# A change to a kernel

A Trainium2 kernel in raw Bass. Each change is traced through the code before it is run; then its result is given, and at the end why.

## The inputs

From the reference program:

~~~python
kernel_name = 'mk_adj_resnorm_d4_adj_r2_5aa681'
~~~

The reference program's inputs, by name, type and shape:

~~~text
x: float32 [16, 512, 128]
adj: float32 [16, 512, 512]
L0_gnn_weight: float32 [128, 128]
L0_gnn_bias: float32 [128]
L1_gnn_W1: float32 [5, 128, 256]
L1_gnn_b1: float32 [5, 256]
L1_gnn_W2: float32 [5, 256, 128]
L1_gnn_b2: float32 [5, 128]
L1_gnn_fusion_w: float32 [5]
L2_gnn_W_w: float32 [128, 128]
L2_gnn_W_b: float32 [128]
L2_gnn_a_w: float32 [256]
L2_gnn_a_b: float32 [1]
L3_gnn_w_se: float32 [3, 128]
L3_gnn_b_se: float32 [3]
L3_gnn_conv1_w: float32 [128, 128, 1]
L3_gnn_bn1_g: float32 [128]
L3_gnn_bn1_b: float32 [128]
L3_gnn_bn1_m: float32 [128]
L3_gnn_bn1_v: float32 [128]
L3_gnn_conv2_w: float32 [128, 128, 17]
L3_gnn_bn2_g: float32 [128]
L3_gnn_bn2_b: float32 [128]
L3_gnn_bn2_m: float32 [128]
L3_gnn_bn2_v: float32 [128]
L3_gnn_w_msg: float32 [128, 128]
L3_gnn_b_msg: float32 [128]
L3_gnn_w_ih: float32 [384, 256]
L3_gnn_b_ih: float32 [384]
L3_gnn_w_hh: float32 [384, 128]
L3_gnn_b_hh: float32 [384]
~~~

## The kernel

This version passes the check below. Parts that the changes do not touch are left out, as marked.

~~~python
import concourse.bass as bass
from concourse import mybir
from contextlib import ExitStack
B, N, D = 16, 512, 128
NC = N // 128
HID = 256
GROUPS = [[(0, 25)], [(0, 9)], [(0, 1), (9, 15)], [(6, 9), (12, 15)], [(3, 6), (9, 12)]]
NG = len(GROUPS)
NODES = 25
PT, PJ = 3, 5
NT = PT + 1
R = PJ * NODES
SUB = 15
NU = R + (NG - 1) * PJ * SUB
SPAN = [(g[0][0], g[-1][1]) for g in GROUPS]
TAPS = 17
PAD = TAPS // 2
EVEN, ODD = TAPS // 2 + 1, TAPS // 2
HALF = N // 2
# ... lines 20 to 25 left out
A1, A2, WB, G1, BB1, M1, V1, G2, BB2, M2, V2, BIH, BHH, HB = 0, 1, 2, 3, 4, 5, 6, 7, 8, 9, 10, 11, 14, 17
NROWS = HB + NG * HID // 128
# ... lines 28 to 31 left out
def network_kernel(nc, a, out):
# ... lines 33 to 36 left out
    X = mybir.AxisListType.X
    ctx = ExitStack()
    with ctx:
# ... lines 40 to 45 left out
        def f(ap):
            return ap.bitcast(f32)
# ... lines 48 to 50 left out
        bank = low + [pair[:, 0, :], pair[:, 1, :], ctx.enter_context(nc.psum_tensor("bank7", [128, 512], f32))]
# ... lines 52 to 55 left out
        AG_BANK = bank[5]
# ... lines 57 to 59 left out
        ident = sb("ident", [128, 128])
        ones = sb("ones", [128, 128])
# ... lines 62 to 71 left out
        msg_bias = sb("msg_bias", [64, NC, D], f32r)
        ones_r = sb("ones_r", [64, 128], f32r)
        cols = sb("cols", [128, NROWS])
        bn_scale = sb("bn_scale", [128, 2])
# ... lines 76 to 79 left out
        adj_nat = [sb(f"adj_nat{i}", [128, NC, N]) for i in range(2)]
        x_nat = [sb(f"x_nat{i}", [128, NC, D]) for i in range(2)]
# ... lines 82 to 86 left out
        x_hi = sb("x_hi", [128, NC, D], f32r)
        x_lo = sb("x_lo", [128, NC, D], f32r)
        x1 = sb("x1", [128, NC, D])
        x2 = sb("x2", [128, NC, D])
        y3 = sb("y3", [128, NC, D])
        agg_sb = sb("agg_sb", [128, N])
# ... lines 93 to 96 left out
        x3 = sb("x3", [128, NC, D])
        st = [sb(f"st{i}", [128, NC, 6]) for i in range(4)]
        mv = [sb(f"mv{i}", [128, NC, 2]) for i in range(4)]
        ve = [sb(f"ve{i}", [128, NC]) for i in range(4)]
        rs = [sb(f"rs{i}", [128, NC]) for i in range(4)]
        aT = [sb(f"aT{i}", [128, NC, N]) for i in range(2)]
        first = ExitStack()
# ... lines 104 to 112 stand in the diff
        nat_c2 = xt[0][:, :, :, :].rearrange("p j c d -> p (j c d)")[:, 0:D * TAPS].rearrange("p (i k) -> p i k", k=TAPS)
        nat_sum = xt[1][:, :, :, :].rearrange("p j c d -> p (j c d)")[:, 0:D * ODD].rearrange("p (i k) -> p i k", k=ODD)
        aPT = [early(f"aPT{i}", [128, NC, R]) for i in range(2)]
        TTs = early("TTs", [128, PT, R])
        xP = early("xP", [128, PT, D])
        x1P = early("x1P", [128, PT, D])
        A5 = early("A5", [128, NT, NG, R])
        U = A5[:, 0:PT].rearrange("p t g n -> p t (g n)")[:, :, 0:NU]
        nadjT = early("nadjT", [128, NT, NG, R])
        U0 = early("U0", [128, NG, NODES])
        hT0 = early("hT0", [128, 2 * NG, NODES])
        red0 = early("red0", [128, D])
        hw1 = early("hw1", [128, NG, HID])
        hw2 = early("hw2", [128, NG, 2, D])
# ... lines 127 to 134 left out
        nat_se = early("nat_se", [128, 128])
        nat_c1 = early("nat_c1", [128, 128])
        abc = early("abc", [128, 2, 128])
        msg_bias_f = early("msg_bias_f", [64, NC, D])
        vrows = early("vrows", [32, 128])
        fw = early("fw", [128, 4, NG])
# ... lines 141 to 143 left out
        deg = early("deg", [128, 4, NT * NG])
# ... lines 145 to 147 left out
        mvP = early("mvP", [128, PT, 2])
        veP = early("veP", [128, PT])
        rsP = early("rsP", [128, PT])
# ... lines 151 to 172 left out
        base = sb("base", [128, 2, HALF])
# ... lines 174 to 182 left out
        def hold(eng, s, count):
            if not (isinstance(count, int) and count <= 0):
                eng.wait_ge(s, count)
                eng.nop(nofuse=True)
# ... lines 187 to 206 left out
        def ch(c):
            return slice(c * 128, (c + 1) * 128)
        def bc(ap, n):
            return ap.unsqueeze(1).to_broadcast([ap.shape[0], n, ap.shape[-1]])
        def spread(ap, n):
            return ap.unsqueeze(2).to_broadcast([ap.shape[0], ap.shape[-1], n])
# ... lines 213 to 216 left out
        x_in, adj_in, f_in = sems("x_in", 2), sems("adj_in", 2), sems("f_in", 2)
        fused_out = sem("fused_out")
        pe_aT, ac_aT, dv_aTlo = sems("pe_aT", NC), sems("ac_aT", NC), sems("dv_aTlo", NC)
        ac_xhi, dv_xlo, po_xb = sem("ac_xhi"), sem("dv_xlo"), sem("po_xb")
        pe_agg1, ac_agg1, pe_out0, dv_y1 = sem("pe_agg1"), sem("ac_agg1"), sem("pe_out0"), sem("dv_y1")
        dv_st, dv_mv, dv_ve, po_rs = sems("dv_st", 4), sems("dv_mv", 4), sems("dv_ve", 4), sems("po_rs", 4)
# ... lines 223 to 227 left out
        pe_out2, dv_q0, dv_q1, dv_dq, dv_y3, dv_x3 = [sem(n) for n in (
            "pe_out2", "dv_q0", "dv_q1", "dv_dq", "dv_y3", "dv_x3")]
        before = []
        def ready(names):
# ... lines 232 to 239 stand in the diff
        q_wps, q_whi, q_wlo = ready("q_wps q_whi q_wlo")
        q_fuse, q_fe, q_own, q_x1c, q_nP, q_aThi = ready("q_fuse q_fe q_own q_x1c q_nP q_aThi")
        q_aP, q_aPT, q_TT, q_TTs, q_o = ready("q_aP q_aPT q_TT q_TTs q_o")
        q_xPb, q_rsP = ready("q_xPb q_rsP")
        q_A1, q_A5, q_dg1, q_dg2, q_dgz, q_dgp, q_dgi, q_B, q_BT, q_nT = ready("q_A1 q_A5 q_dg1 q_dg2 q_dgz q_dgp q_dgi q_B q_BT q_nT")
        q_U0, q_U0s, q_hid0, q_S0, q_S0s, q_o0 = ready("q_U0 q_U0s q_hid0 q_S0 q_S0s q_o0")
        q_U, q_Us, q_hid, q_hT, q_S2, q_S2s, q_o2, q_ob, q_fu = ready("q_U q_Us q_hid q_hT q_S2 q_S2s q_o2 q_ob q_fu")
        blocks = ([nat_w1[:, :], nat_ww[:, 1, :], nat_se[:, :]], [nat_se[:, :], nat_c1[:, :]]
                  + [nat_ih[:, g, h, :] for g in range(3) for h in range(2)] + [nat_hh[:, g, :] for g in range(3)]
# ... lines 249 to 255 stand in the diff
            if i < TAPS:
                return TAP + 2 * (i - EVEN) + 1
            return TAP + TAPS - 1 if i == TAPS + EVEN - 1 else SUMTAP + i - TAPS
        with nc.Block() as block:
            @block.sync
# ... lines 261 to 272 stand in the diff
                    sp.dma_start(xt[t][:, :, :, :].rearrange("p j c d -> p j (c d)"),
# ... lines 274 to 285 stand in the diff
                x_tile(1)
                x_tile(2)
                for j in range(PJ):
                    sp.dma_start(xP[NODES * j:NODES * (j + 1), :, :],
                                 a["x"][1:B].rearrange(five, j=PJ)[j, 0:NODES]).then_inc(q_xP, 16)
# ... lines 291 to 298 left out
                sp.wait_ge(q_zero, 2)
                for row in (0, 32):
                    for c in range(NC):
                        sp.dma_start(msg_bias_f[row:row + 1, c, :], a["L3_gnn_b_msg"].unsqueeze(0)).then_inc(q_mbf, 16)
            @block.gpsimd
# ... lines 304 to 314 stand in the diff
                g.memset(msg_bias_f[:, :, :], 0.0).then_inc(q_zero, 1)
                pool.wait_ge(q_ident, 1)
                pool.wait_ge(q_zero, 2)
                g.tensor_copy(plainT[:, 0, D:D + 1], ident[:, 0:1]).then_inc(q_unit, 1)
# ... lines 319 to 340 left out
            def _(act):
# ... lines 342 to 351 left out
                def copy_rows(t):
                    act.wait_ge(q_aP, t + 1)
                    if t > 1:
                        act.wait_ge(q_TT, t - 1)
                    s.activation(aPT[t % 2][:, :, :], bank[4 if t == 0 else 7][:, 0:NC * R].rearrange(
# ... lines 357 to 363 stand in the diff
                def relu_hidden(gi):
                    for h in range(2):
# ... lines 366 to 368 left out
                        lo, hi = SPAN[gi]
# ... lines 370 to 378 left out
                def round_weights(k):
                    act.wait_ge(q_wps, k + 2)
                    w_bank = W_BANK[k + 1]
                    if k < 0:
                        s.activation(wseT[:, :], w_bank[:, 256:259], ACT.Identity)
                        s.activation(plainT[:, :, 0:D], w_bank[:, 0:256].rearrange("p (a b) -> p a b", a=2),
                                     ACT.Identity).then_inc(q_whi, 1)
                    else:
                        s.activation(w_hi[:, 4 * k:4 * k + 4, :], w_bank[:, :].rearrange("p (a b) -> p a b", a=4),
                                     ACT.Identity).then_inc(q_whi, 1)
                act.wait_ge(x_in[0], 16)
                s.activation(x_hi[:, :, :], x_nat[0][:, :, :], ACT.Identity).then_inc(ac_xhi, 1)
# ... lines 391 to 452 stand in the diff
            def _(dve):
                v = nc.vector
                def rest_of_adjacency(mc):
                    dve.wait_ge(q_aThi, mc + 1)
                    v.tensor_tensor(aT_lo[:, mc, :], bank[mc][:, :], f(aT_hi[:, mc, :]), ALU.subtract).then_inc(dv_aTlo[mc], 1)
                def degrees(rows_, lo, hi, k):
                    d = deg[0:rows_, :, lo:hi]
                    dve.wait_ge(q_A5, k)
                    v.tensor_scalar(d[:, 1], d[:, 3], 0.0, None, ALU.is_equal).then_inc(q_dg1, 1)
                    dve.wait_ge(q_dg1, k)
                    v.tensor_tensor(d[:, 0], d[:, 3], d[:, 1], ALU.add).then_inc(q_dg2, 1)
                    v.tensor_scalar(d[:, 1], d[:, 1], -1.0, 1.0, ALU.mult, ALU.add).then_inc(q_dgz, 1)
                def inverse_degrees(rows_, lo, hi, k):
                    dve.wait_ge(q_dgz, k)
                    dve.wait_ge(q_dgp, k)
# ... lines 468 to 473 stand in the diff
                                    spread(deg[0:R, 3, NG * t:NG * t + 4], R), ALU.mult).then_inc(q_nT, 1)
                def rest_of_weights(k):
                    if k >= 0:
                        dve.wait_ge(q_whi, k + 2)
                        v.tensor_tensor(w_lo[:, 4 * k:4 * k + 4, :], W_BANK[k + 1][:, :].rearrange("p (a b) -> p a b", a=4),
                                        f(w_hi[:, 4 * k:4 * k + 4, :]), ALU.subtract).then_inc(q_wlo, 1)
# ... lines 480 to 503 left out
                def dot(j, c):
                    return v.tensor_tensor_reduce(prod[:, j, c, :], x2[:, c, :], v12[:, j, :], 1.0, 0.0,
                                                  ALU.mult, ALU.add, ef[:, j, c:c + 1])
                v.memset(CM, 0.0).then_inc(q_mask, 1)
                dve.wait_ge(q_mask, 1)
                for gi, spans in enumerate(GROUPS):
# ... lines 510 to 546 stand in the diff
                                ALU.add).then_inc(dv_y1, 1)
                hold(dve, dv_y1, 1)
                first_statistics(0, lambda c: x1[:, c, :])
# ... lines 550 to 560 stand in the diff
                for c in range(1, NC):
# ... lines 562 to 577 stand in the diff
                dve.wait_ge(q_fe, 1)
                v.reduce_sum(fmx[:, 1:2], fw[:, 2, :], X).then_inc(q_fuse, 1)
                dve.wait_ge(q_fuse, 3)
                v.reciprocal(fmx[:, 2:3], fmx[:, 1:2]).then_inc(q_fuse, 1)
# ... lines 582 to 584 left out
                v.scalar_tensor_tensor(hb2[0:R, :, :], hb2[0:R, :, :], -1.0, spread(wm[0:R, :], D), ALU.mult,
                                       ALU.mult).then_inc(q_fuse, 1)
                dve.wait_ge(q_fuse, 6)
                v.reduce_sum(hsum[0:R, :], hb2[0:R, :, :].rearrange("p g d -> p d g"), X).then_inc(q_fuse, 1)
# ... lines 589 to 594 stand in the diff
                v.tensor_tensor(c12[:, 0:1], c12[:, 0:1], ab_col[:, :], ALU.add)
                hold(dve, dv_x1r, 1)
                for c in range(1, NC):
                    last = dot(1, c)
                last.then_inc(q_own, 1)
                dve.wait_ge(q_ww, 16 * 3)
# ... lines 601 to 609 stand in the diff
                for gi in range(NG):
                    o = bank[4][0:NODES, ch(gi)] if gi < 4 else bank[6][0:NODES, 0:D]
# ... lines 612 to 619 left out
                v.tensor_tensor(x1[0:NODES, 0, :], red0[0:NODES, :], fused_in[0][:, :], ALU.add).then_inc(dv_fused, 1)
                hold(dve, dv_fused, 1)
                v.bn_stats(st[1][:, 0, :], x1[:, 0, :]).then_inc(dv_st[1], 1)
                hold(dve, dv_st[1], 1)
# ... lines 624 to 631 stand in the diff
                hold(dve, dv_x2, 1)
                dot(1, 0).then_inc(dv_f, 1)
                hold(dve, ac_pf, 1)
                v.tensor_copy(x_hi[:, :, 0], pef[:, 1, :]).then_inc(dv_pfh, 1)
                dve.wait_ge(dv_pfh, 1)
                v.tensor_tensor(x_lo[:, :, 0], pef[:, 1, :], f(x_hi[:, :, 0]), ALU.subtract).then_inc(dv_pf, 1)
                for c in range(NC):
                    hold(dve, ac_xs[c], 1)
                    v.scalar_tensor_tensor(x_lo[:, c, 1:D], x2[:, c, 1:D], pef[:, 1, c:c + 1], f(x_hi[:, c, 1:D]),
                                           ALU.mult, ALU.subtract).then_inc(dv_xs[c], 1)
# ... lines 642 to 647 stand in the diff
                v.tensor_tensor(bn_bias[:, :], cols[:, M1:M2 + 1:M2 - M1], bn_scale[:, :], ALU.mult).then_inc(q_bns, 1)
                dve.wait_ge(q_bns, 2)
                v.tensor_tensor(bn_bias[:, :], cols[:, BB1:BB2 + 1:BB2 - BB1], bn_bias[:, :], ALU.subtract)
                v.tensor_tensor(gate_bias[:, 0:2], cols[:, BIH:BIH + 2], cols[:, BHH:BHH + 2], ALU.add).then_inc(q_gb, 1)
                dve.wait_ge(q_gb, 1)
                v.tensor_scalar(gate_bias[:, 0:2], gate_bias[:, 0:2], 0.5, None, ALU.mult)
                v.tensor_scalar(gate_bias[:, 2:3], cols[:, BHH + 2:BHH + 3], 0.5, None, ALU.mult).then_inc(q_gb, 1)
# ... lines 655 to 667 stand in the diff
                                ALU.add).then_inc(q_nP, 1)
                hold(dve, q_nP, 1)
                for t in range(PT):
                    last = v.bn_stats(stP[0:R, t, :], x1P[0:R, t, :])
                last.then_inc(q_nP, 1)
                hold(dve, q_nP, 2)
                for t in range(PT):
                    last = v.bn_aggr(mvP[0:R, t, :], stP[0:R, t, :])
# ... lines 676 to 681 stand in the diff
                                pef[:, 0, :].rearrange("p (b c) -> p b c", b=2), ALU.mult).then_inc(dv_q0, 1)
# ... lines 683 to 687 left out
                for c in range(NC):
# ... lines 689 to 725 stand in the diff
            @block.tensor
            def _(pe):
# ... lines 728 to 734 stand in the diff
                    last.then_inc(q_aP, 1)
                def block_rows(t):
                    pe.wait_ge(q_B, t + 1)
                    if t == 0:
                        for gi in range(NG):
                            last = t_.transpose(bank[6][0:NODES, NODES * gi:NODES * (gi + 1)],
                                                A5[0:NODES, 0, gi, 0:NODES], ident[0:NODES, 0:NODES])
                    else:
                        for mc in (t - 1, 3):
                            pe.wait_ge(ac_aT[mc], 1)
                        for gi in range(NG):
                            o = bank[t - 1][0:R, R * gi:R * (gi + 1)] if gi < 4 else bank[3][0:R, R * (t - 1):R * t]
                            last = t_.transpose(o, A5[0:R, t, gi, :], ident[0:R, 0:R])
                    last.then_inc(q_BT, 1)
                def own_sums(t, graphs):
                    pe.wait_ge(q_aPT, t + 1)
# ... lines 751 to 758 stand in the diff
                    pe.wait_ge(q_TTs, t + 1)
                    return t_.matmul(bank[7][0:R, ch(t)], TTs[:, t, :], w0[:, :], start=True, stop=True)
                def hidden(gi):
                    pe.wait_ge(q_Us, PT)
                    lo, hi = SPAN[gi]
# ... lines 764 to 789 left out
                def transpose_weights(k):
                    for i, w in enumerate(blocks[0] if k < 0 else blocks[1][4 * k:4 * k + 4]):
                        last = t_.transpose(W_BANK[k + 1][:, ch(i)], w, ident[:, :])
                    last.then_inc(q_wps, 1)
                def transpose_second(mc):
                    if mc > 1:
                        pe.wait_ge(dv_aTlo[mc - 2], 2)
                    for c in range(NC):
                        last = t_.transpose(AT_BANK[mc % 2][:, ch(c)], adj_nat[1][:, c, ch(mc)], ident[:, :])
                    last.then_inc(pe_aT[mc], 1)
                pe.wait_ge(q_ident, 1)
                pe.wait_ge(q_mask, 2)
                for gi in range(NG):
                    last = t_.transpose(bank[5 + gi // 4][0:R, R * (gi % 4):R * (gi % 4 + 1)], CM[0:R, gi, :], ident[0:R, 0:R])
                last.then_inc(q_mt, 1)
                pe.wait_ge(adj_in[0], 16)
                for mc in range(NC):
# ... lines 807 to 826 stand in the diff
                    last = t_.matmul(AG_BANK[:, ch(c)], agg_sb[:, ch(c)], w0[:, :], start=True, stop=True)
# ... lines 828 to 839 stand in the diff
                for j in range(2):
# ... lines 841 to 855 stand in the diff
                    o = bank[5][0:NODES, ch(gi)] if gi < 4 else bank[6][0:NODES, 0:D]
# ... lines 857 to 875 stand in the diff
                    pe.wait_ge(dv_xs[mc], 1)
# ... lines 877 to 907 stand in the diff
                for t in range(PT):
                    t_.matmul(bank[2 + t][:, 0:R], x1P[0:R, t, :], nadjT[0:R, t + 1, 0, :], start=True, stop=True)
# ... lines 910 to 926 stand in the diff
                pe.wait_ge(q_mb, 3)
                pe.wait_ge(q_wlo, NW // 4)
# ... lines 929 to 1468 left out
~~~

## The check

Each version is built for the chip and then run in the instruction-level simulator with its race detector on. The run must end, and the outputs must be finite and agree with the reference within bounds. A version can fail by a data race, a semaphore race, a deadlock, NaN or inf, wrong values, a read of memory that it has not written, or a refusal by the build. The simulator fills memory that was never written with NaN and refuses most reads of bytes that still belong to an earlier tile.

## Change 1, to the kernel above

~~~diff
--- before.py
+++ after.py
@@ -104,9 +104,11 @@
         def early(name, shape, dt=f32):
             return first.enter_context(nc.sbuf_tensor(name, shape, dt))
         flat1 = adj_nat[1][:, :, :].rearrange("p c m -> p (c m)")
-        A0 = flat1[:, 0:NT * R].rearrange("p (t n) -> p t n", t=NT)
-        CM = flat1[:, 512:512 + NG * R].rearrange("p (g n) -> p g n", g=NG)
-        GM = flat1[:, 1152:1152 + NG * R].rearrange("p (g n) -> p g n", g=NG)
+        CM = flat1[:, 0:NG * R].rearrange("p (g n) -> p g n", g=NG)
+        GM = flat1[:, 640:640 + NG * R].rearrange("p (g n) -> p g n", g=NG)
+        BD = flat1[:, 1280:1280 + R]
+        EY = flat1[:, 1408:1408 + NODES]
+        AB = flat1[:, 1440:1440 + NT * NODES].rearrange("p (t n) -> p t n", t=NT)
         adjP = aT[1][:, 0:PT, :]
         S0, tmp0 = prod[:, 0], prod[:, 1]
         xt = [early(f"xt{i}", [128, PJ, NC, D]) for i in range(PT)]
@@ -232,8 +234,8 @@
             made = [nc.alloc_semaphore(name=name) for name in names.split()]
             before.extend(made)
             return made
-        q_zero, q_ident, q_mask, q_mt, q_gm, q_unit = ready("q_zero q_ident q_mask q_mt q_gm q_unit")
-        q_cst, q_cst2, q_row, q_blk, q_adjP, q_xP, q_h, q_ww, q_wt, q_wc2, q_mbf = ready("q_cst q_cst2 q_row q_blk q_adjP q_xP q_h q_ww q_wt q_wc2 q_mbf")
+        q_zero, q_ident, q_bd, q_mask, q_mt, q_gm, q_unit = ready("q_zero q_ident q_bd q_mask q_mt q_gm q_unit")
+        q_cst, q_cst2, q_row, q_adjP, q_xP, q_h, q_ww, q_wt, q_wc2, q_mbf = ready("q_cst q_cst2 q_row q_adjP q_xP q_h q_ww q_wt q_wc2 q_mbf")
         q_xr = ready("q_xr0 q_xr1 q_xr2")
         q_cols, q_colsb, q_bnv, q_bnr, q_bns, q_sc1, q_sc2, q_sum = ready("q_cols q_colsb q_bnv q_bnr q_bns q_sc1 q_sc2 q_sum")
         q_abc, q_v, q_vsb, q_c12, q_gb, q_mb = ready("q_abc q_v q_vsb q_c12 q_gb q_mb")
@@ -249,7 +251,8 @@
                   + [nat_c2[:, :, k] for k in range(TAPS)] + [nat_sum[:, :, k] for k in range(ODD)])
         W_BANK = [bank[i] for i in (4, 1, 4, 6, 5, 0, 1, 6, 5, 0)]
         TT_BANK = [bank[4], bank[7], bank[0]]
-        LATE = [[4], [5], [6, 7], [8], []]
+        LATE = [[2], [3], [4, 5], [6, 7], [8]]
+        LATE_AT = [[2], [3], [], [], []]
         def tapblk(i):
             if i < EVEN:
                 return TAP + 2 * i
@@ -261,12 +264,7 @@
             def _(sp):
                 sp.dma_start(x_nat[0][:, :, :], x_v[0]).then_inc(x_in[0], 16)
                 sp.dma_start(adj_nat[0][:, :, :], adj_v[0]).then_inc(adj_in[0], 16)
-                sp.wait_ge(q_zero, 1)
                 rows = a["adj"][1:B].rearrange("(t j) n m -> j n t m", j=PJ)
-                sp.dma_start(A0[0:NODES, 0, 0:NODES], a["adj"][0, 0:NODES, 0:NODES]).then_inc(q_blk, 16)
-                for j in range(PJ):
-                    sp.dma_start(A0[NODES * j:NODES * (j + 1), 1:NT, NODES * j:NODES * (j + 1)],
-                                 rows[j, 0:NODES, :, 0:NODES]).then_inc(q_blk, 16)
                 for j in range(PJ):
                     sp.dma_start(adjP[NODES * j:NODES * (j + 1), :, :], rows[j, 0:NODES]).then_inc(q_adjP, 16)
                 def x_tile(t):
@@ -274,12 +272,13 @@
                                  a["x"][1 + PJ * t:1 + PJ * (t + 1)].rearrange("j (p c) d -> p j (c d)", p=128)).then_inc(q_xr[t], 16)
                 x_tile(0)
                 sp.dma_start(hw1[:, :, :], a["L1_gnn_W1"].rearrange("g i h -> i g h")).then_inc(q_h, 16)
-                sp.dma_start(hw2[:, :, :, :], a["L1_gnn_W2"].rearrange("g (h p) o -> p g h o", h=2)).then_inc(q_h, 16)
                 for dst, src in ((fw[:, 0, :], a["L1_gnn_fusion_w"].partition_broadcast(128)),
                                  (hb2[:, :, :], a["L1_gnn_b2"].partition_broadcast(128)),
                                  (ab_col[:, :], a["L2_gnn_a_b"].partition_broadcast(128)),
                                  (se_bias[:, :], a["L3_gnn_b_se"].partition_broadcast(128))):
                     sp.dma_start(dst, src).then_inc(q_cst2, 16)
+                sp.dma_start(hw2[:, :, :, :], a["L1_gnn_W2"].rearrange("g (h p) o -> p g h o", h=2)).then_inc(q_h, 16)
+                sp.wait_ge(q_zero, 1)
                 sp.dma_start(nat_ww[:, 0, :], a["L2_gnn_W_w"]).then_inc(q_ww, 16)
                 sp.dma_start(nat_ww[:, 1, :], a["L3_gnn_w_msg"]).then_inc(q_ww, 16)
                 sp.dma_start(nat_se[0:3, :], a["L3_gnn_w_se"]).then_inc(q_ww, 16)
@@ -304,11 +303,17 @@
             def _(pool):
                 g = nc.gpsimd
                 g.memset(ident[:, :], 0.0)
-                g.memset(nat_se[:, :], 0.0)
-                g.memset(A0, 0.0).then_inc(q_zero, 1)
+                g.memset(BD, 1.0)
+                g.memset(nat_se[:, :], 0.0).then_inc(q_zero, 1)
                 pool.wait_ge(q_zero, 1)
                 g.affine_select(out=ident[:, :], in_=ident[:, :], compare_op=ALU.not_equal, fill=1.0, base=0,
                                 pattern=[[-1, 128]], channel_multiplier=1).then_inc(q_ident, 1)
+                BD3 = BD[0:R].rearrange("p (j n) -> p j n", j=PJ)
+                g.affine_select(out=BD3, in_=BD3, compare_op=ALU.is_ge, fill=0.0, base=0,
+                                pattern=[[-NODES, PJ], [0, NODES]], channel_multiplier=1).then_inc(q_bd, 1)
+                pool.wait_ge(q_bd, 1)
+                g.affine_select(out=BD3, in_=BD3, compare_op=ALU.is_ge, fill=0.0, base=NODES - 1,
+                                pattern=[[NODES, PJ], [0, NODES]], channel_multiplier=-1).then_inc(q_bd, 1)
                 for tile_, value in ((neg_half[:, :], -0.5), (ones[:, :], 1.0), (f(ones_r[:, :]), 1.0), (c1[:, :, :], 0.0),
                                      (plainT[:, 0, D:DX], 0.0), (f(G[:, :, :, :]), 0.0)):
                     g.memset(tile_, value)
@@ -357,7 +362,10 @@
                         "p (c r) -> p c r", c=NC), ACT.Identity).then_inc(q_aPT, 1)
                 def copy_sums(t):
                     act.wait_ge(q_TT, t + 1)
-                    s.activation(TTs[:, t, :], TT_BANK[t][:, 0:R], ACT.Identity).then_inc(q_TTs, 1)
+                    s.activation(TTs[:, t, 0:R - NODES].rearrange("p (j n) -> p j n", n=NODES),
+                                 TT_BANK[t][:, 0:(PJ - 1) * R].rearrange("p (j n) -> p j n", n=R)[:, :, 0:NODES], ACT.Identity)
+                    s.activation(TTs[:, t, R - NODES:R], TT_BANK[t][:, (PJ - 1) * R - NODES:(PJ - 1) * R], ACT.Identity
+                                 ).then_inc(q_TTs, 1)
                 def copy_u(t):
                     act.wait_ge(q_U, t + 1)
                     s.activation(U[:, t, :], bank[2 + t][:, 0:NU], ACT.Identity).then_inc(q_Us, 1)
@@ -391,62 +399,60 @@
                 for mc in range(NC):
                     act.wait_ge(pe_aT[mc], 1)
                     s.activation(aT_hi[:, mc, :], bank[mc][:, :], ACT.Identity).then_inc(q_aThi, 1)
+                act.wait_ge(q_cols, 1)
+                s.activation(cols[:, :], bank[7][:, 0:NROWS], ACT.Identity).then_inc(q_colsb, 1)
+                act.wait_ge(pe_agg1, 1)
+                s.activation(agg_sb[:, :], AG_BANK[:, :], ACT.Identity).then_inc(ac_agg1, 1)
                 copy_rows(0)
                 copy_rows(1)
-                act.wait_ge(pe_agg1, 1)
-                s.activation(agg_sb[:, :], AG_BANK[:, :], ACT.Identity).then_inc(ac_agg1, 1)
-                act.wait_ge(q_cols, 1)
-                s.activation(cols[:, :], bank[7][:, 0:NROWS], ACT.Identity).then_inc(q_colsb, 1)
-                for mc in range(NC):
+                for mc in (2, 0, 1, 3):
                     act.wait_ge(dv_aTlo[mc], 1)
                     s.activation(aT[0][:, mc, :], bank[mc][:, :], ACT.Identity).then_inc(ac_aT[mc], 1)
-                copy_rows(2)
                 act.wait_ge(q_U0, 1)
                 s.activation(U0[:, :, :], bank[6][:, 0:R].rearrange("p (g n) -> p g n", g=NG), ACT.Identity).then_inc(q_U0s, 1)
                 copy_sums(0)
+                copy_rows(2)
+                act.wait_ge(q_fuse, 2)
+                s.activation(fw[:, 2, :], fw[:, 1, :], ACT.Exp).then_inc(q_fe, 1)
                 act.wait_ge(q_v, 1)
                 s.activation(v12[:, :, :], bank[7][:, 128:384].rearrange("p (a b) -> p a b", a=2),
                              ACT.Identity).then_inc(q_vsb, 1)
-                act.wait_ge(q_fuse, 2)
-                s.activation(fw[:, 2, :], fw[:, 1, :], ACT.Exp).then_inc(q_fe, 1)
                 act.wait_ge(q_S0, 1)
                 s.activation(S0[0:NODES, 0:4, :], bank[5][0:NODES, :].rearrange("p (g d) -> p g d", g=4), ACT.Identity)
                 s.activation(S0[0:NODES, 4, :], bank[6][0:NODES, 0:D], ACT.Identity).then_inc(q_S0s, 1)
+                copy_sums(1)
+                round_weights(-1)
                 act.wait_ge(dv_f, 1)
                 s.activation(pef[:, 1, :], ef[:, 1, :], ACT.Exp, bias=c12[:, 1:2]).then_inc(ac_pf, 1)
                 hold(act, ac_pf, 1)
                 for c in range(NC):
                     s.activation(x_hi[:, c, 1:D], x2[:, c, 1:D], ACT.Identity, scale=pef[:, 1, c:c + 1]).then_inc(ac_xs[c], 1)
-                copy_sums(1)
-                round_weights(-1)
+                copy_sums(2)
                 act.wait_ge(dv_e, 1)
                 s.activation(pef[:, 0, :], ef[:, 0, :], ACT.Exp, bias=c12[:, 0:1]).then_inc(ac_pe, 1)
                 act.wait_ge(pe_agg2, 1)
                 s.activation(agg_sb[:, :], AG_BANK[:, :], ACT.Identity).then_inc(ac_agg2, 1)
+                round_weights(0)
                 act.wait_ge(x_in[1], 16)
                 s.activation(x_hi[:, :, :], x_nat[1][:, :, :], ACT.Identity).then_inc(ac_xhi, 1)
-                copy_sums(2)
-                round_weights(0)
                 round_weights(1)
-                act.wait_ge(q_mbf, 16 * 2 * NC)
-                s.activation(msg_bias[:, :, :], msg_bias_f[:, :, :], ACT.Identity).then_inc(q_mb, 1)
                 def split_second(mc):
                     act.wait_ge(pe_aT[mc], 2)
                     s.activation(aT_hi[:, mc, :], AT_BANK[mc % 2][:, :], ACT.Identity)
                     s.activation(aT[1][:, mc, :], AT_BANK[mc % 2][:, :], ACT.Identity).then_inc(ac_aT[mc], 1)
                 split_second(0)
-                round_weights(2)
-                round_weights(3)
-                split_second(1)
                 for t in range(PT):
                     copy_u(t)
                 relu_hidden(0)
-                split_second(2)
-                split_second(3)
+                split_second(1)
+                act.wait_ge(q_mbf, 16 * 2 * NC)
+                s.activation(msg_bias[:, :, :], msg_bias_f[:, :, :], ACT.Identity).then_inc(q_mb, 1)
                 for gi in range(NG):
                     copy_s2(gi)
                     if gi + 1 < NG:
                         relu_hidden(gi + 1)
+                    for mc in LATE_AT[gi]:
+                        split_second(mc)
                     for k in LATE[gi]:
                         round_weights(k)
             @block.vector
@@ -468,6 +474,13 @@
                     v.tensor_tensor(deg[0:rows_, 3, lo:hi], deg[0:rows_, 2, lo:hi], deg[0:rows_, 1, lo:hi],
                                     ALU.mult).then_inc(q_dgi, 1)
                     dve.wait_ge(q_dgi, k)
+                def mask_blocks(t):
+                    for gi in range(NG):
+                        last = v.tensor_tensor_reduce(A5[0:R, t, gi, :].rearrange("p (j n) -> p j n", j=PJ),
+                                                      bc(AB[0:R, t, :], PJ),
+                                                      GM[0:R, gi, :].rearrange("p (j n) -> p j n", j=PJ), 1.0, 0.0,
+                                                      ALU.mult, ALU.add, deg[0:R, 3, NG * t + gi:NG * t + gi + 1])
+                    return last
                 def scale_columns(t):
                     dve.wait_ge(q_BT, t + 1)
                     v.tensor_tensor(nadjT[0:R, t, 0:4, :], bank[t - 1][0:R, 0:4 * R].rearrange("p (a b) -> p a b", a=4),
@@ -510,37 +523,40 @@
                     for lo, hi in spans:
                         last = v.memset(CM[:, gi, :].rearrange("p (j n) -> p j n", n=NODES)[:, :, lo:hi], 1.0)
                 last.then_inc(q_mask, 1)
+                dve.wait_ge(q_ident, 1)
+                v.reduce_sum(EY[0:R], ident[0:R, 0:R].rearrange("p (j n) -> p n j", n=NODES), X).then_inc(q_A1, 1)
                 dve.wait_ge(q_zero, 2)
                 v.memset(f(G[:, :, 0, 11:13]), 1.0)
                 v.memset(f(G[:, :, 1, 9:11]), 1.0)
                 dve.wait_ge(q_mt, 1)
                 v.tensor_tensor(GM[0:R, 0:4, :], bank[5][0:R, 0:4 * R].rearrange("p (a b) -> p a b", a=4), CM[0:R, 0:4, :], ALU.mult)
-                v.tensor_tensor(GM[0:R, 4, :], bank[6][0:R, 0:R], CM[0:R, 4, :], ALU.mult)
+                v.tensor_tensor(GM[0:R, 4, :], bank[6][0:R, 0:R], CM[0:R, 4, :], ALU.mult).then_inc(q_gm, 1)
                 v.tensor_copy(rm[0:R, 0:4], bank[5][0:R, 0:3 * R + 1:R])
                 v.tensor_copy(rm[0:R, 4:5], bank[6][0:R, 0:1]).then_inc(q_gm, 1)
+                dve.wait_ge(q_bd, 2)
+                dve.wait_ge(q_gm, 1)
+                v.tensor_tensor(GM[0:R, :, :], GM[0:R, :, :], bc(BD[0:R], NG), ALU.mult).then_inc(q_gm, 1)
                 dve.wait_ge(ac_xhi, 1)
                 v.tensor_tensor(x_lo[:, :, :], x_nat[0][:, :, :], f(x_hi[:, :, :]), ALU.subtract).then_inc(dv_xlo, 1)
                 for mc in range(NC):
                     rest_of_adjacency(mc)
-                dve.wait_ge(q_blk, 16 * (PJ + 1))
-                dve.wait_ge(q_gm, 1)
-                dve.wait_ge(q_ident, 1)
-                v.tensor_tensor(A0[0:R], A0[0:R], bc(ident[0:R, 0:R], NT), ALU.add).then_inc(q_A1, 1)
-                hold(dve, q_A1, 1)
+                dve.wait_ge(adj_in[0], 16)
+                dve.wait_ge(q_gm, 3)
+                v.tensor_tensor(AB[0:NODES, 0, :], adj_nat[0][0:NODES, 0, 0:NODES], ident[0:NODES, 0:NODES], ALU.add
+                                ).then_inc(q_A1, 1)
+                hold(dve, q_A1, 2)
                 for gi in range(NG):
-                    last = v.tensor_tensor_reduce(A5[0:NODES, 0, gi, 0:NODES], A0[0:NODES, 0, 0:NODES], GM[0:NODES, gi, 0:NODES],
+                    last = v.tensor_tensor_reduce(A5[0:NODES, 0, gi, 0:NODES], AB[0:NODES, 0, :], GM[0:NODES, gi, 0:NODES],
                                                   1.0, 0.0, ALU.mult, ALU.add, deg[0:NODES, 3, gi:gi + 1])
                 last.then_inc(q_A5, 1)
                 degrees(NODES, 0, NG, 1)
-                for t in range(1, NT):
-                    for gi in range(NG):
-                        last = v.tensor_tensor_reduce(A5[0:R, t, gi, :], A0[0:R, t, :], GM[0:R, gi, :], 1.0, 0.0,
-                                                      ALU.mult, ALU.add, deg[0:R, 3, NG * t + gi:NG * t + gi + 1])
-                last.then_inc(q_A5, 1)
+                dve.wait_ge(q_adjP, 16 * PJ)
+                v.tensor_tensor(AB[0:R, 1:NT, :], adjP[0:R, :, 0:NODES], bc(EY[0:R], PT), ALU.add).then_inc(q_A1, 1)
+                hold(dve, q_A1, 3)
+                mask_blocks(1)
                 inverse_degrees(NODES, 0, NG, 1)
                 v.tensor_tensor(A5[0:NODES, 0, :, 0:NODES], A5[0:NODES, 0, :, 0:NODES],
                                 spread(deg[0:NODES, 3, 0:NG], NODES), ALU.mult).then_inc(q_B, 1)
-                degrees(R, NG, NT * NG, 2)
                 dve.wait_ge(pe_out0, 1)
                 dve.wait_ge(po_xb, 1)
                 v.tensor_tensor(x1[:, :, :], AG_BANK[:, :].rearrange("p (c d) -> p c d", c=NC), x1[:, :, :],
@@ -550,11 +566,7 @@
                 dve.wait_ge(q_BT, 1)
                 v.tensor_tensor(nadjT[0:NODES, 0, :, 0:NODES], bank[6][0:NODES, 0:R].rearrange("p (g n) -> p g n", g=NG),
                                 spread(deg[0:NODES, 3, 0:NG], NODES), ALU.mult).then_inc(q_nT, 1)
-                dve.wait_ge(q_colsb, 1)
-                dve.nop(nofuse=True)
-                for j in range(2):
-                    last = v.tensor_scalar(abc[:, j, :], ones[:, :], cols[:, A1 + j:A1 + j + 1], None, ALU.mult)
-                last.then_inc(q_abc, 1)
+                mask_blocks(2)
                 hold(dve, po_rs[0], 1)
                 v.tensor_scalar(x1[:, 0, :], x1[:, 0, :], mv[0][:, 0, 0:1], rs[0][:, 0:1], ALU.subtract,
                                 ALU.mult).then_inc(dv_x1, 1)
@@ -562,16 +574,20 @@
                     last = v.tensor_scalar(x2[:, c, :], x1[:, c, :], mv[0][:, c, 0:1], rs[0][:, c:c + 1],
                                            ALU.subtract, ALU.mult)
                 last.then_inc(dv_x1r, 1)
+                mask_blocks(3).then_inc(q_A5, 1)
+                degrees(R, NG, NT * NG, 2)
+                dve.wait_ge(q_colsb, 1)
+                dve.nop(nofuse=True)
                 v.tensor_scalar(bn_bias[:, :], cols[:, V1:V2 + 1:V2 - V1], EPS, None, ALU.add).then_inc(q_bnv, 1)
-                inverse_degrees(R, NG, NT * NG, 2)
-                for t in range(1, NT):
-                    v.tensor_tensor(A5[0:R, t], A5[0:R, t], spread(deg[0:R, 3, NG * t:NG * (t + 1)], R), ALU.mult).then_inc(q_B, 1)
+                for j in range(2):
+                    last = v.tensor_scalar(abc[:, j, :], ones[:, :], cols[:, A1 + j:A1 + j + 1], None, ALU.mult)
+                last.then_inc(q_abc, 1)
                 dve.wait_ge(q_cst2, 16 * 4)
                 v.reduce_max(fmx[:, 0:1], fw[:, 0, :], X).then_inc(q_fuse, 1)
                 dve.wait_ge(q_fuse, 1)
                 v.tensor_scalar(fw[:, 1, :], fw[:, 0, :], fmx[:, 0:1], None, ALU.subtract).then_inc(q_fuse, 1)
                 dve.wait_ge(q_hid0, 1)
-                v.tensor_tensor(hT0[:, :, :], bank[4][:, 0:2 * NG * NODES].rearrange("p (g n) -> p g n", n=NODES),
+                v.tensor_tensor(hT0[:, :, :], bank[2][:, 0:2 * NG * NODES].rearrange("p (g n) -> p g n", n=NODES),
                                 spread(cols[:, HB:HB + 2 * NG], NODES), ALU.add).then_inc(q_own, 1)
                 dve.wait_ge(q_own, 1)
                 v.tensor_scalar(hT0[:, :, :], hT0[:, :, :], 0.0, None, ALU.max).then_inc(q_own, 2)
@@ -589,6 +605,9 @@
                 dve.wait_ge(q_fuse, 7)
                 dve.wait_ge(dv_x1, 1)
                 v.tensor_tensor(fused_in[0][:, :], x1[0:NODES, 0, :], hsum[0:NODES, :], ALU.subtract).then_inc(q_x1c, 1)
+                inverse_degrees(R, NG, NT * NG, 2)
+                for t in range(1, NT):
+                    v.tensor_tensor(A5[0:R, t], A5[0:R, t], spread(deg[0:R, 3, NG * t:NG * (t + 1)], R), ALU.mult).then_inc(q_B, 1)
                 dve.wait_ge(q_vsb, 1)
                 v.tensor_copy(c12[:, :], bank[7][:, 384:386]).then_inc(q_c12, 1)
                 dve.wait_ge(q_c12, 1)
@@ -601,9 +620,6 @@
                 dve.nop(nofuse=True)
                 v.tensor_scalar(nat_w1[:, 1:D], nat_ww[:, 0, 1:D], nat_ww[:, 0, 0:1], None, ALU.subtract)
                 v.tensor_copy(nat_w1[:, 0:1], cols[:, WB:WB + 1]).then_inc(q_sc1, 1)
-                scale_columns(1)
-                scale_columns(2)
-                scale_columns(3)
                 dve.wait_ge(q_own, 4)
                 dve.wait_ge(q_o0, 1)
                 dve.nop(nofuse=True)
@@ -624,8 +640,7 @@
                 v.bn_aggr(mv[1][:, 0, :], st[1][:, 0, :]).then_inc(dv_mv[1], 1)
                 hold(dve, dv_mv[1], 1)
                 v.tensor_scalar(ve[1][:, 0:1], mv[1][:, 0, 1:2], EPS, None, ALU.add).then_inc(dv_ve[1], 1)
-                v.tensor_tensor(nadjT[0:R, 1:NT, 4, :], bank[3][0:R, 0:PT * R].rearrange("p (a b) -> p a b", a=PT),
-                                spread(deg[0:R, 3, NG + 4:NT * NG:NG], R), ALU.mult).then_inc(q_nT, 1)
+                scale_columns(1)
                 hold(dve, po_rs[1], 1)
                 v.tensor_scalar(x2[:, 0, :], x1[:, 0, :], mv[1][:, 0, 0:1], rs[1][:, 0:1], ALU.subtract,
                                 ALU.mult).then_inc(dv_x2, 1)
@@ -642,6 +657,10 @@
                 for c in range(NC):
                     last = dot(0, c)
                 last.then_inc(dv_e, 1)
+                scale_columns(2)
+                scale_columns(3)
+                v.tensor_tensor(nadjT[0:R, 1:NT, 4, :], bank[3][0:R, 0:PT * R].rearrange("p (a b) -> p a b", a=PT),
+                                spread(deg[0:R, 3, NG + 4:NT * NG:NG], R), ALU.mult).then_inc(q_nT, 1)
                 dve.wait_ge(q_bnr, 1)
                 v.tensor_tensor(bn_scale[:, :], bn_scale[:, :], cols[:, G1:G2 + 1:G2 - G1], ALU.mult).then_inc(q_bns, 1)
                 dve.wait_ge(q_bns, 1)
@@ -655,13 +674,6 @@
                 dve.wait_ge(q_wt, 16 * 3)
                 dve.nop(nofuse=True)
                 v.tensor_scalar(nat_c1[:, :], nat_c1[:, :], bn_scale[:, 0:1], None, ALU.mult).then_inc(q_sc1, 1)
-                dve.wait_ge(q_bns, 2)
-                dve.wait_ge(q_wc2, 16)
-                dve.nop(nofuse=True)
-                v.tensor_scalar(nat_c2, nat_c2, bn_scale[:, 1:2], None, ALU.mult).then_inc(q_sc2, 1)
-                dve.wait_ge(q_sc2, 1)
-                dve.wait_ge(q_TT, 2)
-                v.tensor_tensor(nat_sum, nat_c2[:, :, 0:TAPS - 1:2], nat_c2[:, :, 1:TAPS:2], ALU.add).then_inc(q_sum, 1)
                 dve.wait_ge(q_o, 1)
                 dve.wait_ge(q_xPb, 1)
                 v.tensor_tensor(x1P[0:R, :, :], bank[7][0:R, 0:PT * D].rearrange("p (t d) -> p t d", t=PT), xP[0:R, :, :],
@@ -676,6 +688,13 @@
                 last.then_inc(q_nP, 1)
                 hold(dve, q_nP, 3)
                 v.tensor_scalar(veP[0:R, :], mvP[0:R, :, 1], EPS, None, ALU.add).then_inc(q_nP, 1)
+                rest_of_weights(0)
+                rest_of_weights(1)
+                hold(dve, q_rsP, 1)
+                for t in range(PT):
+                    last = v.tensor_scalar(x1P[0:R, t, :], x1P[0:R, t, :], mvP[0:R, t, 0:1], rsP[0:R, t:t + 1], ALU.subtract,
+                                           ALU.mult)
+                last.then_inc(q_nP, 1)
                 hold(dve, pe_out2, 1)
                 hold(dve, ac_pe, 1)
                 v.tensor_tensor(dq[:, 0, :].rearrange("p (b c) -> p b c", b=2), OUT2[:, :, :, D],
@@ -689,37 +708,35 @@
                     last = v.scalar_tensor_tensor(y3[:, c, :], OUT2[:, c // 2, c % 2, 0:D], dq[:, 2, c:c + 1],
                                                   x2[:, c, :], ALU.mult, ALU.add)
                 last.then_inc(dv_y3, 1)
+                dve.wait_ge(q_bns, 2)
+                dve.wait_ge(q_wc2, 16)
+                dve.nop(nofuse=True)
+                v.tensor_scalar(nat_c2, nat_c2, bn_scale[:, 1:2], None, ALU.mult).then_inc(q_sc2, 1)
+                dve.wait_ge(q_sc2, 1)
+                dve.wait_ge(q_TT, 2)
+                v.tensor_tensor(nat_sum, nat_c2[:, :, 0:TAPS - 1:2], nat_c2[:, :, 1:TAPS:2], ALU.add).then_inc(q_sum, 1)
                 hold(dve, dv_y3, 1)
                 first_statistics(2, lambda c: y3[:, c, :])
-                rest_of_weights(0)
-                rest_of_weights(1)
-                hold(dve, q_rsP, 1)
-                for t in range(PT):
-                    last = v.tensor_scalar(x1P[0:R, t, :], x1P[0:R, t, :], mvP[0:R, t, 0:1], rsP[0:R, t:t + 1], ALU.subtract,
-                                           ALU.mult)
-                last.then_inc(q_nP, 1)
-                hold(dve, po_rs[2], 1)
-                for c in range(NC):
-                    last = v.tensor_scalar(x3[:, c, :], y3[:, c, :], mv[2][:, c, 0:1], rs[2][:, c:c + 1], ALU.subtract, ALU.mult)
-                last.then_inc(dv_x3, 1)
-                rest_of_weights(2)
-                rest_of_weights(3)
-                dve.wait_ge(ac_xhi, 2)
-                v.tensor_tensor(x_lo[:, :, :], x_nat[1][:, :, :], f(x_hi[:, :, :]), ALU.subtract).then_inc(dv_xlo, 1)
                 def rest_of_second(mc):
                     dve.wait_ge(ac_aT[mc], 2)
                     v.tensor_tensor(aT_lo[:, mc, :], AT_BANK[mc % 2][:, :], f(aT_hi[:, mc, :]), ALU.subtract
                                     ).then_inc(dv_aTlo[mc], 1)
                 rest_of_second(0)
                 rest_of_second(1)
-                rest_of_second(2)
-                rest_of_second(3)
+                hold(dve, po_rs[2], 1)
+                for c in range(NC):
+                    last = v.tensor_scalar(x3[:, c, :], y3[:, c, :], mv[2][:, c, 0:1], rs[2][:, c:c + 1], ALU.subtract, ALU.mult)
+                last.then_inc(dv_x3, 1)
+                dve.wait_ge(ac_xhi, 2)
+                v.tensor_tensor(x_lo[:, :, :], x_nat[1][:, :, :], f(x_hi[:, :, :]), ALU.subtract).then_inc(dv_xlo, 1)
                 dve.wait_ge(q_mb, 1)
                 v.tensor_tensor(msg_bias_f[32:64, :, :], msg_bias_f[32:64, :, :], f(msg_bias[32:64, :, :]), ALU.subtract
                                 ).then_inc(q_mb, 1)
                 dve.wait_ge(q_mb, 2)
                 v.tensor_copy(msg_bias[32:64, :, :], msg_bias_f[32:64, :, :]).then_inc(q_mb, 1)
                 for gi in range(NG):
+                    for mc in LATE_AT[gi]:
+                        rest_of_second(mc)
                     for k in LATE[gi]:
                         rest_of_weights(k)
                     add_group(gi)
@@ -728,7 +745,7 @@
                 t_ = nc.tensor
                 def transpose_rows(t):
                     if t > 1:
-                        pe.wait_ge(q_colsb, 1)
+                        pe.wait_ge(q_aPT, t)
                     o = bank[4 if t == 0 else 7]
                     for mc in range(NC):
                         last = t_.transpose(o[:, R * mc:R * (mc + 1)], adjP[0:R, t, mc:N:NC], ident[0:R, 0:R])
@@ -751,8 +768,9 @@
                     pe.wait_ge(q_xr[t], 16)
                     for j in graphs:
                         for mc in range(NC):
-                            last = t_.matmul(TT_BANK[t][:, NODES * j:NODES * (j + 1)], xt[t][:, j, mc, :],
-                                             aPT[t % 2][:, mc, NODES * j:NODES * (j + 1)], start=(mc == 0), stop=(mc == NC - 1))
+                            lo = 0 if j < PJ - 1 else NODES
+                            last = t_.matmul(TT_BANK[t][:, 100 * j:100 * (j + 1)], xt[t][:, j, mc, :],
+                                             aPT[t % 2][:, mc, lo:lo + 100], start=(mc == 0), stop=(mc == NC - 1))
                     if PJ - 1 in graphs:
                         last.then_inc(q_TT, 1)
                 def own_outputs(t):
@@ -807,20 +825,20 @@
                     for c in range(NC):
                         last = t_.transpose(bank[mc][:, ch(c)], adj_nat[0][:, c, ch(mc)], ident[:, :])
                     last.then_inc(pe_aT[mc], 1)
-                pe.wait_ge(q_adjP, 16 * PJ)
-                transpose_rows(0)
-                transpose_rows(1)
+                pe.wait_ge(q_row, 16 * 13)
+                pe.wait_ge(q_gm, 2)
+                t_.transpose(bank[7][:, 0:NROWS], vrows[0:NROWS, :], ident[0:NROWS, 0:NROWS]).then_inc(q_cols, 1)
                 pe.wait_ge(ac_xhi, 1)
                 pe.wait_ge(dv_xlo, 1)
-                pe.wait_ge(q_gm, 1)
                 for mc in range(NC):
                     pe.wait_ge(dv_aTlo[mc], 1)
                     last = three(pe, AG_BANK[:, :], x_hi[:, mc, :], x_lo[:, mc, :], aT_hi[:, mc, :], aT_lo[:, mc, :],
                                  mc == 0, mc == NC - 1)
                 last.then_inc(pe_agg1, 1)
-                pe.wait_ge(q_row, 16 * 13)
-                pe.wait_ge(q_aPT, 2)
-                t_.transpose(bank[7][:, 0:NROWS], vrows[0:NROWS, :], ident[0:NROWS, 0:NROWS]).then_inc(q_cols, 1)
+                pe.wait_ge(q_adjP, 16 * PJ)
+                pe.wait_ge(q_colsb, 1)
+                transpose_rows(0)
+                transpose_rows(1)
                 pe.wait_ge(ac_agg1, 1)
                 pe.wait_ge(q_cst, 16 * 2)
                 for c in range(NC):
@@ -828,12 +846,19 @@
                 last.then_inc(pe_out0, 1)
                 block_rows(0)
                 transpose_rows(2)
-                own_sums(0, (0, 1, 2))
+                own_sums(0, (0, 1, 2, 3))
                 pe.wait_ge(dv_x1, 1)
                 pe.wait_ge(q_nT, 1)
                 t_.matmul(bank[6][:, 0:R].rearrange("p (g n) -> p g n", g=NG), x1[0:NODES, 0, :], nadjT[0:NODES, 0, :, 0:NODES],
                           start=True, stop=True).then_inc(q_U0, 1)
-                own_sums(0, (3, 4))
+                own_sums(0, (4,))
+                pe.wait_ge(q_U0s, 1)
+                pe.wait_ge(q_h, 16 * 2)
+                pe.wait_ge(ac_aT[2], 1)
+                for i in range(2 * NG):
+                    last = t_.matmul(bank[2][:, NODES * i:NODES * (i + 1)], hw1[:, i // 2, ch(i % 2)], U0[:, i // 2, :],
+                                     start=True, stop=True)
+                last.then_inc(q_hid0, 1)
                 pe.wait_ge(q_abc, 1)
                 pe.wait_ge(q_aPT, 3)
                 pe.wait_ge(q_ww, 16 * 3)
@@ -841,15 +866,6 @@
                     t_.matmul(bank[7][:, ch(1 + j)], abc[:, j, :], nat_ww[:, 0, :], start=True, stop=True)
                     last = t_.matmul(bank[7][:, 384 + j:385 + j], abc[:, j, :], cols[:, WB:WB + 1], start=True, stop=True)
                 last.then_inc(q_v, 1)
-                pe.wait_ge(q_U0s, 1)
-                pe.wait_ge(q_h, 16 * 2)
-                pe.wait_ge(q_TTs, 1)
-                for i in range(2 * NG):
-                    last = t_.matmul(bank[4][:, NODES * i:NODES * (i + 1)], hw1[:, i // 2, ch(i % 2)], U0[:, i // 2, :],
-                                     start=True, stop=True)
-                last.then_inc(q_hid0, 1)
-                block_rows(1)
-                block_rows(2)
                 pe.wait_ge(q_own, 3)
                 pe.wait_ge(dv_y1, 1)
                 for gi in range(NG):
@@ -857,19 +873,25 @@
                     for h in range(2):
                         last = t_.matmul(o, hT0[:, 2 * gi + h, :], hw2[:, gi, h, :], start=(h == 0), stop=(h == 1))
                 last.then_inc(q_S0, 1)
-                block_rows(3)
+                block_rows(1)
                 pe.wait_ge(q_S0s, 1)
+                pe.wait_ge(q_TTs, 1)
                 for gi in range(NG):
                     o = bank[4][0:NODES, ch(gi)] if gi < 4 else bank[6][0:NODES, 0:D]
                     last = t_.matmul(o, nadjT[0:NODES, 0, gi, 0:NODES], S0[0:NODES, gi, :], start=True, stop=True)
                 last.then_inc(q_o0, 1)
+                block_rows(2)
+                block_rows(3)
                 pe.wait_ge(q_c12, 1)
                 own_sums(1, range(PJ))
+                pe.wait_ge(q_nT, 2)
+                own_sums(2, range(PJ))
                 pe.wait_ge(q_own, 5)
                 pe.wait_ge(q_sc1, 1)
                 transpose_weights(-1)
-                pe.wait_ge(q_nT, 2)
-                own_sums(2, (0, 1, 2))
+                for t in range(PT):
+                    last = own_outputs(t)
+                last.then_inc(q_o, 1)
                 pe.wait_ge(dv_pf, 1)
                 for mc in range(NC):
                     pe.wait_ge(ac_xs[mc], 1)
@@ -877,31 +899,20 @@
                     last = three(pe, AG_BANK[:, :], x_hi[:, mc, :], x_lo[:, mc, :], aT_hi[:, mc, :], aT_lo[:, mc, :],
                                  mc == 0, mc == NC - 1)
                 last.then_inc(pe_agg2, 1)
-                own_sums(2, (3,))
+                pe.wait_ge(q_wt, 16 * 3)
+                pe.wait_ge(q_sc1, 2)
+                pe.wait_ge(q_nT, 3)
+                transpose_weights(0)
                 pe.wait_ge(ac_agg2, 1)
                 pe.wait_ge(q_whi, 1)
                 pe.wait_ge(q_unit, 1)
                 for c in range(NC):
                     last = t_.matmul(OUT2[:, c // 2, c % 2, :], agg_sb[:, ch(c)], wwT, start=True, stop=True)
                 last.then_inc(pe_out2, 1)
-                own_sums(2, (4,))
-                for t in range(PT):
-                    last = own_outputs(t)
-                last.then_inc(q_o, 1)
-                pe.wait_ge(q_wt, 16 * 3)
-                pe.wait_ge(q_sc1, 2)
-                pe.wait_ge(q_nT, 3)
-                transpose_weights(0)
                 transpose_weights(1)
                 pe.wait_ge(adj_in[1], 16)
                 pe.wait_ge(q_TTs, PT)
                 transpose_second(0)
-                pe.wait_ge(q_sum, 1)
-                pe.wait_ge(dv_y3, 1)
-                transpose_weights(2)
-                transpose_weights(3)
-                pe.wait_ge(q_wlo, 1)
-                transpose_second(1)
                 pe.wait_ge(q_wlo, 2)
                 pe.wait_ge(q_nP, 5)
                 pe.wait_ge(q_nT, NT + 1)
@@ -910,17 +921,20 @@
                     t_.matmul(bank[2 + t][:, R:NU].rearrange("p (g j n) -> p g j n", g=NG - 1, j=PJ), x1P[0:R, t, :],
                               nadjT[0:R, t + 1, 1:NG, :].rearrange("p g (j n) -> p g j n", j=PJ)[:, :, :, 0:SUB],
                               start=True, stop=True).then_inc(q_U, 1)
-                transpose_second(2)
-                transpose_second(3)
                 hidden(0)
+                transpose_second(1)
+                pe.wait_ge(q_sum, 1)
+                pe.wait_ge(dv_y3, 1)
                 for gi in range(NG):
                     second_layer(gi)
                     if gi + 1 < NG:
                         hidden(gi + 1)
+                    for mc in LATE_AT[gi]:
+                        transpose_second(mc)
                     for k in LATE[gi]:
                         if k in (4, 5):
                             pe.wait_ge(dv_aTlo[k - 2], 2)
-                        else:
+                        elif k > 5:
                             pe.wait_ge(q_wlo, {6: 3, 7: 4, 8: 5}[k])
                         transpose_weights(k)
                     mix_nodes(gi)
~~~

### Trace

1. The hunks in order.
 - flat1 views: A0 goes; CM 0:625, GM 640:1265, BD 1280:1405, EY 1408:1433, AB 1440:1540.
 - Semaphores: q_blk out, q_bd in. LATE changed, LATE_AT new.
 - SP: block loads dropped, the q_zero wait and the hw2 load moved down.
 - Pool: BD built by two selects.
 - ACT: copy_sums reads a strided TT_BANK; the order of copies changed.
 - DVE: mask_blocks, EY, AB, GM times BD; degrees(2), inverse_degrees(2), scale_columns, the nat_c2/nat_sum work and the weight remainders moved.
 - PE: own_sums writes 100 columns per graph; column transpose moved before the rows; hid0 moved from bank 4 to bank 2; block_rows, own_sums, own_outputs, transpose_weights and transpose_second moved.

2. Do the new views fit and stay apart? R = 125, NG*R = 625, NT*NODES = 100. flat1 has 4*512 = 2048 columns; the ends 625, 1265, 1405, 1433 and 1540 each lie below the next start. No overlap.

3. Is BD complete before its selects? BD is memset before nat_se, whose increment makes q_zero 1; Pool waits for it. The first select keeps p >= 25j, the second waits q_bd 1 and keeps p <= 25j+24. That is the block diagonal. DVE waits q_bd 2 before using it.

4. q_gm: GM[4] gives 1, the rm copies give 2, the product with BD gives 3. The product waits q_gm 1, so the preceding GM writes have finished. PE waits q_gm 2 before AG_BANK (bank 5), which covers both the GM reads and the rm reads of banks 5 and 6. AB's users wait q_gm 3.

5. Values of A5. EY[p, n] sums ident over j, giving 1 where p mod 25 = n. AB[R, 1:NT] = adjP's first 25 columns + EY, after q_adjP 80, and `hold(dve, q_A1, 3)` counts EY 1, AB0 2, AB 3. For row 25j+i, the broadcast AB times block-masked GM reproduces (A+I) in the own block and zero elsewhere. For graph 0, adj_nat[0] chunk c must be row c*128+p, because x1 chunk 0 supplies `x1[0:NODES, 0, :]` as nodes 0..24; so AB0 holds the right 25 rows. `adj_in[0]` is awaited.

6. SP: nat_se[0:3] is loaded after q_zero 1, so the memset is finished first. adjP needs no memset. q_h still totals 32.

7. Do copy_sums' columns match own_sums? Graph j < 4 writes 100j:100j+100 from row-columns 0:100; its own 25 columns are at 100j+25j = 125j. The copy takes 125j:125j+25 for j = 0..3. Graph 4 uses lo = 25, so its block starts at 400+75 = 475; the copy takes 475:500. All are written. Each group of four matmuls closes before the next start, so clearing the bank's bits harms no open sum.

8. Bank 7, first part. The cols transpose writes 0:27; ACT reads it for q_colsb; PE waits q_colsb 1, then transpose_rows(1) writes bank 7; transpose_rows(2) waits `q_aPT, t` = 2. The v matmuls wait q_aPT 3. own_sums(1) waits q_c12, whose DVE copy waited q_vsb. This stretch is ordered.

9. hid0 in bank 2: PE waits ac_aT[2], ACT's read after dv_aTlo[2]. DVE reads bank 2 for hT0 before q_own 3. block_rows(3), the next writer, follows PE's q_own 3 wait. Ordered. Bank 4: o0 waits q_TTs 1, so copy_sums(0)'s read is over.

10. Can DVE and Pool lock up, since degrees(2) now comes after `hold(dve, po_rs[0], 1)`? Pool's order of its degree power and po_rs[0] is in left-out lines; no claim is rested on it. Elsewhere the chain moves: PE's U0 needs dv_x1; ACT copy_sums(0) gets q_TT 1 from own_sums(0,(4,)); copy_rows(2) then gives q_aPT 3; DVE's q_fuse 2 releases q_fe; q_own 3 releases S0; q_B 2 comes after that with no need of block_rows; o0 follows. No printed cycle.

11. Bank 7, second part. own_sums(1) writes TT_BANK[1] = bank 7, columns 0:500, and raises q_TT to 2. ACT then runs copy_sums(1), which reads bank 7 at columns 0:25, 125:150, 250:275, 375:400 and 475:500 and raises q_TTs to 2. What is PE's next write to bank 7? PE runs own_sums(2) (bank 0), transpose_weights(-1) (bank 4), then `for t in range(PT): last = own_outputs(t)`. own_outputs is `pe.wait_ge(q_TTs, t + 1)` and a matmul into `bank[7][0:R, ch(t)]`. For t = 0 the wait is q_TTs >= 1, which copy_sums(0) already met. The write covers columns 0:128 of bank 7, over ACT's 0:25 and 125:128.

12. Does another wait close it? PE's waits after own_sums(1):
 - q_nT 2: DVE scale_columns(1), which needs q_BT 2 and earlier DVE work.
 - q_aPT 3: ACT copy_rows(2), before copy_sums(1) on ACT.
 - q_xr[2]: a DMA.
 - q_own 5: the fifth increment sits in left-out DVE lines, but in the old order PE waited q_own 5 before agg2, and ACT's old copy_sums(1) stood after `act.wait_ge(dv_f, 1)`, itself after the DVE fused sum; the graph-0 outputs depend on ACT only through S0s, which precedes copy_sums(1).
 - q_sc1 1: DVE nat_w1.
 DVE's waits on ACT up to there are q_vsb and q_fe, again before copy_sums(1). None carries the completion of copy_sums(1).

13. What closed it formerly? own_outputs stood after `pe.wait_ge(q_whi, 1)`; ACT raised q_whi in round_weights(-1), directly after copy_sums(1). In the new order `q_whi, 1` comes after own_outputs and the agg2 block, too late. The t = 1 call waits q_TTs 2, but the t = 0 matmul is issued earlier. So PE's write and ACT's read of the same bank and quadrants are unordered; own_sums(2) only takes time. The Trainium skill's PSUM page says two engines on one bank and quadrant must be kept apart by a semaphore, reads included.

14. Remaining places. own_sums(2) in bank 0 follows q_nT 2, after scale_columns(1)'s read. transpose_weights(0) in bank 1 follows q_nT 3; transpose_weights(1) in bank 4 follows q_whi 1. U's banks 2, 3, 4 follow q_nT 5 and q_wlo 2. q_wlo 2 is reachable: PE issues weights 0 and 1 without waiting on DVE's later pe_out2 work. transpose_second(1) comes after q_wlo 2. These hold.

15. Weighing: masks, column offsets and counts hold; the Pool order is unseen. The printed fault is own_outputs(0) writing bank 7 with no edge from copy_sums(1). It needs no rare schedule for a detector that follows ordering. Forecast: a data race on bank 7.

Verdict before the run: it fails with a data race (chance of passing: 12 in 100).

### Result

The version failed with a data race.

~~~text
PsumBankConflict: PSUM bank conflict (core 0): PE WRITE(bank7) and the earlier Activation READ(bank7) both use PSUM bank 7, partitions 0-31, and nothing orders them: the earlier instruction is Activation instruction #38 and engine PE is only synchronized with Activation instructions through #36.
Prior Instruction I-195 : ACT Activation out=[dt.float32@TTs_set+225:[[375, 128], [1, 25]]] in=[dt.float32@bank7_set+475:[[512, 128], [1, 25]], 0, 1, 0] func=ActivationFunctionType.Identity  update:S[q_TTs]++1
Current Instruction I-863 :  PE Matmult wait:S[q_TTs]>=1 out=[dt.float32@bank7_set:[[512, 125], [1, 128]]] in=[dt.float32@w0_set:[[128, 128], [1, 128]], dt.float32@TTs_set:[[375, 128], [1, 125]]] start_tensor_calc=True stop_tensor_calc=True tile_size=(128, 128) tile_position=(0, 0) 
~~~

## Trying a fix

Steps 11 to 13 found this fault. The prior instruction is the second activation of `copy_sums(1)`, reading bank7 from 475 and writing TTs+225; the current one is `own_outputs(0)`, whose wait `q_TTs>=1` reaches only #36. PE lacks a wait for count 2 before its first bank 7 write.

~~~diff
--- before.py
+++ after.py
@@ -890,4 +890,5 @@
                 pe.wait_ge(q_sc1, 1)
                 transpose_weights(-1)
+                pe.wait_ge(q_TTs, 2)
                 for t in range(PT):
                     last = own_outputs(t)
~~~

The second q_TTs increment rides on the last read of `copy_sums(1)`, so all three writes of bank 7 now follow it. ACT reaches that copy after S0s and q_TT 2, both raised from work PE issued earlier, so no cycle is added; the t = 1 call needed this count anyway, and the third increment is ordered after the second on ACT. The remaining risk is a second fault in the left-out lines, such as the reload of `adj_nat[1]`. Chance of passing: 84 in 100.

The patched version passed the check.

The run confirms the order on bank 7 in the simulator; the patched version was not run on a chip. It cures the fault and gives up only an overlap of `own_outputs(0)` with `copy_sums(1)`. In the cause, "`q_TTs>=1` reaches only #36" is false: that count ends at `copy_sums(0)`, and #36 is PE's whole synchronization. "First bank 7 write" is also false: the `cols` transpose, for one, precedes it.

## Why change 1 failed

The deciding rule is in the check's message and in the Trainium skill's PSUM page: two engines on one bank and quadrant need a semaphore between them, reads included. Before the change, `pe.wait_ge(ac_agg2, 1)` and `pe.wait_ge(q_whi, 1)` stood before `own_outputs`, and ACT raised both after `copy_sums(1)`. By that page a chip raises PSUM_COLLISION and colliding reads return wrong data when the accesses overlap in time.

The trace in hindsight. The forecast was right, and steps 11 to 13 decided it. The list in step 12 of DVE's waits on ACT is short: it leaves out `ac_xhi` 1, `q_aThi` and `q_colsb` 1, all raised before `copy_sums(1)`, so nothing changes. Its claim that the graph-0 outputs depend on ACT "only through S0s" is false: `q_U0s` 1 and `q_colsb` 1 feed `hT0`, and `q_fe` 1 feeds `hsum`; ACT raises these before `copy_sums(1)` too, so the conclusion stands. Step 13 names only `q_whi`; `ac_agg2` also protected the old order. Step 12 leans partly on left-out lines for the fifth `q_own` increment; the message, with PE synchronized only through #36, settles that it carries no later ACT edge. Step 10 leaves the order of Pool's degree work open; the patched version passed, so in the simulator no deadlock hides there.

To carry over. When PE work that rewrites a shared PSUM bank is moved earlier, check that its waits cover the other engines' earlier reads and writes of that bank in the quadrants it touches, not just the arrival of its own operand, and list the waits it used to stand behind.
